# A change to a kernel

A Trainium2 kernel in raw Bass. Each change is traced through the code before it is run; then its result is given, and at the end why.

## The inputs

From the reference program:

~~~python
kernel_name = 'mk_gps_d1_gnn_r8_a1f707'
~~~

The reference program's inputs, by name, type and shape:

~~~text
x: float32 [1250, 512]
src: int32 [40000]
dst: int32 [40000]
edge_attr_20: float32 [40000, 20]
edge_attr_3: float32 [40000, 3]
edge_weight: float32 [40000]
L0_gnn_W_in2f_s: float32 [128, 128]
L0_gnn_W_in2f_v: float32 [128, 128]
L0_gnn_Wf1: float32 [20, 128]
L0_gnn_bf1: float32 [128]
L0_gnn_Wf2: float32 [128, 768]
L0_gnn_bf2: float32 [768]
L0_gnn_W1_s: float32 [256, 128]
L0_gnn_W1_v: float32 [256, 128]
L0_gnn_W2_s: float32 [128, 128]
L0_gnn_W2_v: float32 [128, 128]
L0_mix_Wq: float32 [512, 512]
L0_mix_bq: float32 [512]
L0_mix_Wk: float32 [512, 512]
L0_mix_bk: float32 [512]
L0_mix_Wv: float32 [512, 512]
L0_mix_bv: float32 [512]
L0_mix_Wo: float32 [512, 512]
L0_mix_bo: float32 [512]
L0_mix_gamma: float32 [512]
L0_mix_beta: float32 [512]
L0_ffn_router_w: float32 [8, 512]
L0_ffn_w_gate: float32 [8, 512, 1024]
L0_ffn_w_up: float32 [8, 512, 1024]
L0_ffn_w_down: float32 [8, 1024, 512]
~~~

## The kernel

This version passes the check below. Parts that the changes do not touch are left out, as marked.

~~~python
from contextlib import ExitStack
import concourse.bass as bass
from concourse import mybir
import numpy as np
F32 = mybir.dt.float32
BF16 = mybir.dt.bfloat16
I32 = mybir.dt.int32
U32 = mybir.dt.uint32
ALU = mybir.AluOpType
ACT = mybir.ActivationFunctionType
AX = mybir.AxisListType
P = 128
# ... lines 13 to 20 left out
EK = EF + 1
assert 0 < ELAST < P and EK <= EC
QC = 4
NQ = -(-EK // QC)
FG = 4
GC = FG * QC
NF = -(-NQ // FG)
# ... lines 28 to 30 left out
NB = NG * TS
# ... lines 32 to 47 left out
REC = 32
RC, RONE, RY = 20, 21, 24
RO, RDST, RECW = P, 2 * P, 2 * P + 4
NT = E // P + 1 + NB + 1
RUNS = ((P, 32), (32, 8), (8, 2), (2, 1))
ZI = len(RUNS)
assert all((NB + (q == RUNS[0][1])) * (w // q - 1) + (q == RUNS[0][1]) <= P for w, q in RUNS)
H = 8
EX, HID = 8, 1024
# ... lines 57 to 70 left out
C_REV = C_IOTA + NB
C_ONE = C_REV + EX
C_TILE = C_ONE + P
C_RANK = C_TILE + SCOLS
NKEEP = C_RANK + P
C_TRI2 = NKEEP
C_PICK = C_TRI2 + P
C_REACH = C_PICK + ZI * NB
C_INV = C_REACH + ZI
C_OWN = C_INV + ZI
C_MASK = C_OWN + ZI
C_SEL = C_MASK + ZI
C_COL = C_SEL + NB
C_DUMP = C_COL + P + NB - 1
NCONST = C_DUMP + NBLK + 1
def constants():
# ... lines 87 to 91 left out
    c[:, C_ONE:C_ONE + P] = 1.0
    c[:, C_TILE:C_RANK] = np.arange(P)[:, None] + P * np.arange(SCOLS)
    c[:, C_RANK:NKEEP] = 1 + np.arange(P)
# ... lines 95 to 98 left out
    pick = c[:, C_PICK:C_REACH].reshape(P, ZI, NB)
    for d, (w, q) in enumerate(RUNS):
# ... lines 101 to 104 left out
        c[:, C_REACH + d] = np.where(used, (k + 1) * q, 1)
        c[:, C_OWN + d] = np.where(used, -(k + 1), 0)
        c[:, C_INV + d] = 1.0 / q
        c[:, C_MASK + d] = np.full(P, w - 1, np.int32).view(np.float32)
        if d == 0:
            first = (p >= NB * m) & (p < NB * m + P // q)
            c[first, C_REACH], c[first, C_OWN] = 0, p[first] - NB * m
# ... lines 112 to 125 left out
def gps_layer(nc, t, out):
    ctx = ExitStack()
    with ctx:
# ... lines 129 to 138 left out
        bank = [psum[:, i * 512:(i + 1) * 512] for i in range(8)]
        const = sb("const", [P, NKEEP])
        ident = const[:, C_ID:C_ID + P]
# ... lines 142 to 146 left out
        st_group = sb("st_group", [1, SCOLS * P // (NS // TS), 8], I32)
        scratch = sb("scratch", [P, TS * SCOLS * P])
        st_tile = scratch[0:1, :].bitcast(I32).rearrange("p (s j) -> p s j", j=TS)
        passes = sb("passes", [1, 1], I32)
        perm = sb("perm", [1, NB], I32)
        pair = sb("pair", [P, 2, NC_, 2])
        slot_f = sb("slot_f", [P, 2, NC_])
        slots = sb("slots", [P, 2, NC_], I32)
        tok_b = sb("tok_b", [P, NC_, 2], BF16)
        starts = sb("starts", [1, 2 * EX + 1], I32)
# ... lines 157 to 176 left out
        load_c = sem("load_c")
# ... lines 178 to 184 left out
        with ExitStack() as inner:
            def sbi(name, shape, dt=F32):
                return inner.enter_context(nc.sbuf_tensor(name, shape, dt))
            to_i = sbi("to_i", [P, EK], I32)
            sconst = sbi("sconst", [P, NCONST - NKEEP])
            at_i = sbi("at_i", [P, EK], I32)
            at_f = sbi("at_f", [P, EK])
            bk = sbi("bk", [P, EK], BF16)
            from_i = sbi("from_i", [P, EK], I32)
# ... lines 194 to 196 left out
            base_i = at_i
            base = sbi("base", [P, EK], BF16)
            place_f = sbi("place_f", [P, 2, EK])
            place = sbi("place", [P, EK], I32)
            tri_b, sel_b, col_b = sbi("tri_b", [P, P], BF16), sbi("sel_b", [P, NB], BF16), sbi("col_b", [P, P + NB - 1], BF16)
            cnt_i, nt, off, end = sbi("edges_i", [P, 1], I32), sbi("nt", [P, 1]), sbi("off", [P, 1]), sbi("end", [P, 1])
            diag = sbi("diag", [P // 2, 3, NB])
            picked = sbi("picked", [P, ZI, NB])
            tail, tail_r, no_run = sbi("tail", [P, ZI]), sbi("tail_r", [P, ZI]), sbi("no_run", [P, ZI])
            tail_i, rest_i, zero_at = sbi("tail_i", [P, ZI], I32), sbi("rest_i", [P, ZI], I32), sbi("zero_at", [P, ZI], I32)
# ... lines 207 to 218 left out
            raw = sbi("raw", [P, 2, GC, REC])
# ... lines 220 to 245 left out
            member_s, cast_s, once_mm, counted, based, diag_s = (sem(n_) for n_ in (
                "member_done", "constants_cast", "single_mm", "tiles_counted", "bases_done", "diagonals"))
            COUNTS, TILE_STARTS, ROWS, SORTED, TABLES_A, TABLES = 1, 2, 3, 4, 5, 6
            pos_mm, pos_read, placed_cols, zero_idx, zeros_made, zeroed = (sem(n_) for n_ in (
                "positions_mm", "positions_read", "places_done", "zero_rows_found", "tail_zeros", "tail_zeros_out"))
            raw_in = [sem("edges_in0"), sem("edges_in1")]
            cleared, wf1_clear, one_done, raw_turned, f_done, sq_done, inv_len, cc_done= (sem(n_) for n_ in (
# ... lines 253 to 272 left out
            CC, MM = 64, 5
# ... lines 274 to 295 left out
            assert max(OFFS_AT) < NQ
# ... lines 297 to 300 left out
            assert PROJ_END <= NQ
            if True:
                @block.sync
                def _(sp):
# ... lines 305 to 311 left out
                    sp.dma_start(sconst[:], t["consts"][:, NKEEP:]).then_inc(load_c, 16)
                    sp.dma_start(const[:], t["consts"][:, 0:NKEEP]).then_inc(load_c, 16)
                    def edges(g):
                        c0, n_ = g * GC, min(GC, EF - g * GC)
                        sp.dma_start(raw[:, g % 2, 0:n_, :], rows_[0:P * EF, :].rearrange("(p t) r -> p t r", t=EF)[:, c0:c0 + n_, :]).then_inc(raw_in[g % 2], 16)
                        if c0 + n_ == EF:
                            sp.dma_start(raw[:ELAST, g % 2, n_, :], rows_[P * EF:E, :]).then_inc(raw_in[g % 2], 16)
# ... lines 319 to 322 left out
                    for j in range(QC):
                        sp.dma_start(wf1[j * W:j * W + R, j * P:(j + 1) * P], t["L0_gnn_Wf1"]).then_inc(load_f, 16)
                        sp.dma_start(wf1[j * W + RONE:j * W + RONE + 1, j * P:(j + 1) * P], t["bf1"].rearrange("p o -> o p")).then_inc(load_f, 16)
# ... lines 326 to 332 left out
                    for u in range(NQ):
# ... lines 334 to 338 left out
                        if u == KEYS_IN:
                            sp.wait_ge(quad_mm, u)
                            sp.dma_start(wk[:], t["wk"]).then_inc(load_m, 16)
                            sp.dma_start(wv[:], t["wv"]).then_inc(load_m, 16)
                            for i, n in enumerate(("bk", "bv", "bo", "gamma", "beta")):
                                sp.dma_start(rows[:, i, :], t[n].to_broadcast([P, D])).then_inc(load_m, 16)
                        if u == ZEROS_OUT:
                            sp.wait_ge(quad_mm, u)
                            sp.dma_start(z_rows[N:N + P, :], zeros[:, 0:D]).then_inc(zeros_out, 16)
                            sp.dma_start(acc[N:N + P, :], zeros[:, 0:D]).then_inc(zeros_out, 16)
                            sp.wait_ge(dump_made, 1)
                            sp.dma_start(slot_list.rearrange("(p b) o -> p (b o)", p=P), dump[:].rearrange("p b o -> p (b o)")).then_inc(zeros_out, 16)
                        if u == QUERIES_IN:
                            sp.wait_ge(quad_mm, u)
                            sp.dma_start(bq[:], t["bq"]).then_inc(load_q, 16)
                            sp.dma_start(wq[:], t["wq"]).then_inc(load_q, 16)
                            sp.dma_start(wo[:], t["wo"]).then_inc(load_q, 16)
                            sp.dma_start(bias[:], t["bf2"].to_broadcast([P, D])).then_inc(load_w, 16)
                            sp.dma_start(wf2[:], t["wf2"]).then_inc(load_w, 16)
                            sp.dma_start(w1[:, 0:2, :], t["w1s"]).then_inc(load_w, 16)
                            sp.dma_start(w1[:, 2:4, :], t["w1v"]).then_inc(load_w, 16)
                            sp.dma_start(w2[:, 0, :], t["L0_gnn_W2_s"]).then_inc(load_w, 16)
                            sp.dma_start(w2[:, 1, :], t["L0_gnn_W2_v"]).then_inc(load_w, 16)
                            sp.dma_start(routw[:], t["routw"]).then_inc(load_w, 16)
                            for i, j, d0, p0, m in ROUT_PARTS:
                                sp.dma_start(rout_v[d0:d0 + m, i, :], t["routw"][p0:p0 + 3 * m - 2:3, j, :]).then_inc(load_w, 16)
                        if u - 2 in TURN_AT:
                            c = TURN_AT[u - 2]
                            sp.wait_ge(table_copied, c + 1)
                            sp.dma_start(table[c * CR:(c + 1) * CR, :], tab[:CR, c % 2, :]).then_inc(table_out[c % 2], 16)
                    sp.wait_ge(load_e, 16 * 2)
                    sp.wait_ge(load_w, 16 * (9 + len(ROUT_PARTS)))
                    sp.wait_ge(load_m, 16 * 7)
                    sp.wait_ge(load_q, 16 * 3)
                    for i in range(2):
                        sp.wait_ge(table_out[i], 16 * (NC_ // 2))
                @block.gpsimd
# ... lines 376 to 381 stand in the diff
                    found = Chain(pool, zero_idx)
                    found.n = 1
                    found(nc.gpsimd.tensor_copy(tail_r[:], rest_i[:]))
                    found(nc.gpsimd.tensor_tensor(tail[:], tail[:], tail_r[:], ALU.add))
                    found(nc.gpsimd.tensor_tensor(tail[:], tail[:], k(C_INV), ALU.mult))
                    found(nc.gpsimd.tensor_tensor(tail[:], tail[:], k(C_OWN), ALU.add))
                    found(nc.gpsimd.tensor_scalar(no_run[:], no_run[:], float(1 << 17), None, ALU.mult))
                    found(nc.gpsimd.tensor_tensor(tail[:], no_run[:], tail[:], ALU.add))
                    found(nc.gpsimd.tensor_copy(zero_at[:], tail[:]))
                    pool.wait_ge(zeros_made, 2)
                    for d, (_, q) in enumerate(RUNS):
                        nc.gpsimd.indirect_dma_start(out=edge_list.rearrange("(g a) r -> g (a r)", a=q),
                                                     out_offset=bass.IndirectOffsetOnAxis(ap=zero_at[:, d:d + 1].bitcast(U32), axis=0),
                                                     in_=zeros[:, 0:q * RECW], in_offset=None, bounds_check=NT * P // q - 1, oob_is_err=False).then_inc(zeroed, 16)
                    for u in range(NQ):
                        if u == 0:
                            pool.wait_ge(placed_cols, 1)
                        if u == CC // QC:
                            pool.wait_ge(placed_cols, 2)
                        pool.wait_ge(x_read, u + 1)
                        for j in range(min(QC, EK - u * QC)):
                            c = u * QC + j
                            n_ = P if c < EF else ELAST
                            nc.gpsimd.indirect_dma_start(
                                out=edge_list, out_offset=bass.IndirectOffsetOnAxis(ap=place[:n_, c:c + 1].bitcast(U32), axis=0),
                                in_=rec[:n_, u % 3, j, :], in_offset=None).then_inc(placed[u % 3], 16)
                @block.tensor
                def _(pe):
                    def quad(u):
                        g = u // FG
                        pe.wait_ge(f_done, g + 1)
                        k_ = W * min(QC, EK - u * QC)
                        if u == 0:
                            pe.wait_ge(load_f, 16 * 2 * QC)
                        if u >= 2:
                            pe.wait_ge(x_read, u - 1)
                        nc.tensor.matmul(HP[u % 2][:, 0:k_ * P // W], fT[:k_, g % 2, u % FG, :], wf1[:k_, 0:k_ * P // W], start=True, stop=True).then_inc(quad_mm, 1)
                    def turn_edges(g):
                        pe.wait_ge(one_done, g + 1)
                        if g >= 1:
                            pe.wait_ge(f_done, g)
                        for i in range(min(FG, NQ - g * FG)):
                            n_ = min(QC, EK - (g * FG + i) * QC)
                            ins = nc.tensor.transpose(TQ[:W * n_, i * P:(i + 1) * P], raw[:, g % 2, i * QC:i * QC + n_, :].rearrange("p t r -> p (t r)"), ident)
                        ins.then_inc(raw_turned, 1)
                    def position(n_, b, c0, c1):
# ... lines 428 to 430 left out
                        nc.tensor.matmul(PB[n_ % RING][:, 0:c1 - c0], sel_b[:, b:b + 1].to_broadcast([P, P]), base[:, c0:c1],
                                         start=False, stop=True).then_inc(pos_mm, 1)
                    def turn_x(c):
# ... lines 434 to 438 left out
                        for j in range(DJ):
                            src = xn[:CR, c, 0:P] if j == 0 else xn[:CR, c, P + j - 1:D:3]
                            ins = nc.tensor.transpose(bank[c % 2][:, j * CR:(j + 1) * CR], src, const[:CR, C_ID:C_ID + CR])
# ... lines 442 to 502 left out
                    def turn_o(c):
# ... lines 504 to 508 left out
                        for j in range(DJ):
                            ins = nc.tensor.transpose(bank[2][:, j * CR:(j + 1) * CR], ao[:CR, c % 2, j * P:(j + 1) * P],
                                                      const[:CR, C_ID:C_ID + CR])
# ... lines 512 to 518 left out
                                                   start=(j == 0), stop=(j == DJ - 1))
                        ins.then_inc(p_mm, 1)
                    def fold(n_):
                        pe.wait_ge(w_scaled, n_ + 1)
                        if n_ == 0:
                            for k, w in enumerate((w1[:, 2, :], w1[:, 3, :], w2[:, 0, :])):
                                nc.tensor.transpose(bank[4][:, k * P:(k + 1) * P], w, ident)
                            for j in range(DJ):
                                ins = nc.tensor.matmul(bank[5][:, 0:EX], const[:, C_ONE:C_ONE + P], routw[:, j, :], start=(j == 0), stop=(j == DJ - 1))
                        elif n_ == 1:
                            for a in range(2):
                                nc.tensor.matmul(bank[4][:, a * P:(a + 1) * P], w1T[:, a * P:(a + 1) * P], w2[:, 1, :], start=True, stop=True)
                            nc.tensor.matmul(bank[5][:, 0:2 * P], w2[:, 1, :], w1T, start=True, stop=True)
                            ins = nc.tensor.matmul(bank[5][:, 2 * P:2 * P + EX], w2T, routw[:, 0, :], start=True, stop=True)
                        else:
                            for a in range(2):
                                ins = nc.tensor.matmul(bank[4][:, a * 3 * EX:(a + 1) * 3 * EX], w12T[:, a * P:(a + 1) * P],
                                                       rout_v[:].rearrange("p i e -> p (i e)"), start=True, stop=True)
                        ins.then_inc(once_mm, 1)
                    def turn_final(c):
                        pe.wait_ge(x_final, c + 1)
                        pe.wait_ge(o_turned, min(c + 2, NC_))
                        for j in range(DJ):
                            ins = nc.tensor.transpose(bank[2][:, j * CR:(j + 1) * CR], xrow[:CR, c, j * P:(j + 1) * P], const[:CR, C_ID:C_ID + CR])
                        ins.then_inc(x_turned, 1)
                    def final_logits(c):
                        pe.wait_ge(x_cols, c + 1)
                        pe.wait_ge(o_norm, min(c + 3, NC_))
                        for j in range(DJ):
                            ins = nc.tensor.matmul(bank[0][:CR, 132 + c * EX:132 + (c + 1) * EX], xc[:, c % 2, j, :], routw[:, j, :],
                                                   start=(j == 0), stop=(j == DJ - 1), skip_group_check=True)
                        ins.then_inc(x_turned, 1)
                    pe.wait_ge(cast_s, 1)
                    for b in range(NB):
# ... lines 553 to 569 stand in the diff
                        if u % FG == 2 and u // FG + 1 < NF:
                            turn_edges(u // FG + 1)
                        for b in POS_AT.get(u, ()):
                            position(NB + b, b, CC, EK)
                        if u == SORT_AT + 1:
                            pe.wait_ge(ranked, 1)
                            nc.tensor.matmul(bank[MM][:, 0:3 * NB], const[:P // 2, C_ONE:C_ONE + P], sorted_[:].rearrange("p a b -> p (a b)"),
                                             start=True, stop=True).then_inc(once_mm, 1)
                        if u == TABS_AT - 1:
                            pe.wait_ge(tabs_s, 1)
                            for k in (TS - 1, TS):
                                for j in range(SCOLS):
                                    ins = nc.tensor.matmul(TAB[k][0:1, j * P:(j + 1) * P], tb[:, k, j:j + 1], ident, start=True, stop=True)
                            ins.then_inc(once_mm, 1)
                        if u == TABS_AT:
                            pe.wait_ge(turned_copied, NC_)
                            pe.wait_ge(table_copied, NC_)
                            for k in range(TS - 1):
                                for j in range(SCOLS):
                                    ins = nc.tensor.matmul(TAB[k][0:1, j * P:(j + 1) * P], tb[:, k, j:j + 1], ident, start=True, stop=True)
                            ins.then_inc(once_mm, 1)
                        if u in TURN_AT:
                            turn_x(TURN_AT[u])
                        if u - 1 in TURN_AT:
                            table_rows(TURN_AT[u - 1])
                        if u in K_AT:
                            keys(K_AT[u])
                        if u in V_AT:
                            values(V_AT[u])
                            if V_AT[u]:
                                kv_sums(V_AT[u] - 1)
                        if u == KV_END:
                            kv_sums(NC_ - 1)
                        if u in Q_AT:
# ... lines 604 to 616 left out
                    for u in range(NQ, max(XLOG_AT) + 2):
# ... lines 618 to 622 left out
                def _(act):
                    alink = Chain(act, achain)
                    def lengths(g):
                        act.wait_ge(sq_done, g + 1)
                        alink(nc.scalar.activation(rn[:, g % 2, :], rn[:, g % 2, :], ACT.Ln))
                        nc.scalar.activation(rn[:, g % 2, :], rn[:, g % 2, :], ACT.Exp, scale=-0.5).then_inc(inv_len, 1)
                    def copy_edges(g):
                        act.wait_ge(raw_turned, g + 1)
                        if g >= 2:
                            act.wait_ge(quad_mm, (g - 1) * FG)
                        n_ = min(FG, NQ - g * FG)
                        if g == NF - 1:
                            nc.scalar.copy(fT[:W, g % 2, n_ - 1, :], TQ[:W, (n_ - 1) * P:n_ * P])
                            n_ -= 1
                        nc.scalar.copy(fT[:, g % 2, 0:n_, :], TQ[:, 0:n_ * P].rearrange("p (i e) -> p i e", e=P)).then_inc(f_done, 1)
                    def softplus(u):
                        n_ = P * min(QC, EK - u * QC)
                        x, l = HP[u % 2][:, 0:n_], soft[:, u % 2, 0:n_]
                        act.wait_ge(quad_mm, u + 1)
                        if u >= 2:
                            act.wait_ge(x_read, u - 1)
                        if u == 0:
                            act.wait_ge(wf1_clear, 1)
                        alink(nc.scalar.activation(l, x, ACT.Abs))
                        alink(nc.scalar.activation(l, l, ACT.Exp, scale=-1.0))
                        nc.scalar.activation(l, l, ACT.Ln, scale=0.5, bias=half[:, 0:1]).then_inc(quad_ln, 1)
                    def copy_x(c):
                        act.wait_ge(pe_s, c + 1)
                        if c == 0:
                            act.wait_ge(zeroed, 16 * ZI)
# ... lines 653 to 668 left out
                    def query_exp(i):
                        m, n0, nn = QS[i]
                        act.wait_ge(q_biased, i + 1)
                        if i < 2:
                            act.wait_ge(ks_rows, NC_)
                        else:
                            act.wait_ge(q_rows, i - 1)
                        e = qe[:, i % 2, 0:nn]
                        alink(nc.scalar.activation(e, qT[:, m, n0:n0 + nn], ACT.Relu, scale=-1.0))
                        nc.scalar.activation(e, e, ACT.Exp, scale=-1.0).then_inc(q_exp, 1)
                    def copy_o(c):
                        act.wait_ge(o_turn, c + 1)
                        if c >= 2:
                            act.wait_ge(p_mm, c - 1)
                        if c == 0:
                            act.wait_ge(kv_mm, NC_)
                        nc.scalar.copy(aoT[:, c % 2, :, :], bank[2][:, 0:DJ * CR].rearrange("p (j n) -> p j n", j=DJ)).then_inc(o_turned, 1)
                    def root(c):
                        r = rstd[:CR, c:c + 1]
                        act.wait_ge(mvar, c + 1)
                        alink(nc.scalar.activation(r, r, ACT.Ln))
                        nc.scalar.activation(r, r, ACT.Exp, scale=-0.5).then_inc(mroot, 1)
                    def copy_final(c):
                        act.wait_ge(x_turned, 2 * c + 1)
                        if c < 2:
                            act.wait_ge(q_rows, len(QS))
                        nc.scalar.copy(xc[:, c % 2], bank[2][:, 0:DJ * CR].rearrange("p (j n) -> p j n", j=DJ)).then_inc(x_cols, 1)
                    nc.scalar.preload_act_table_set("natural_log_exp_and_others")
                    act.wait_ge(load_c, 16 * 2)
                    nc.scalar.copy(col_b[:], sconst[:, C_COL - NKEEP:C_COL - NKEEP + P + NB - 1])
                    nc.scalar.copy(tri_b[:], const[:, C_TRI:C_TRI + P])
                    nc.scalar.copy(sel_b[:], sconst[:, C_SEL - NKEEP:C_SEL - NKEEP + NB]).then_inc(cast_s, 1)
                    act.wait_ge(wf1_clear, 1)
# ... lines 702 to 711 stand in the diff
                        if u % FG == 2 and u // FG + 1 < NF:
                            copy_edges(u // FG + 1)
                        if u == ROOT_AT:
                            act.wait_ge(var_ready, 1)
                            alink(nc.scalar.activation(rstd[:CR, :], rstd[:CR, :], ACT.Ln))
                            nc.scalar.activation(rstd[:CR, :], rstd[:CR, :], ACT.Exp, scale=-0.5).then_inc(root_done, 1)
                        if u in TURN_AT:
                            copy_x(TURN_AT[u])
                        if u - 1 in TURN_AT:
                            copy_table(TURN_AT[u - 1])
                        if u in K_AT:
                            key_exp(K_AT[u])
                        if u in Q_AT:
                            query_exp(Q_AT[u])
                        if u in PROJ_AT:
                            copy_o(PROJ_AT[u])
                        if u - 1 in PROJ_AT:
                            root(PROJ_AT[u - 1])
                        if u in OFFS_AT:
                            at_a.update(offsets(act, OFFS_AT[u]))
                        if u in XLOG_AT:
                            copy_final(XLOG_AT[u])
                    for u in range(NQ + 1, max(XLOG_AT) + 1):
                        if u in XLOG_AT:
                            copy_final(XLOG_AT[u])
                @block.vector
                def _(dve):
                    link = dve_chain.on(dve)
                    def weights_a(g):
# ... lines 741 to 747 stand in the diff
                        nc.vector.tensor_reduce(rn[:, g % 2, 0:n_], rsq[:, 0:n_], AX.X, ALU.add).then_inc(sq_done, 1)
                    def weights_b(g):
                        n_ = min(GC, EK - g * GC)
                        r = raw[:, g % 2, 0:n_]
                        if g >= 2:
                            dve.wait_ge(hot_done, (g - 1) * FG)
                        nc.vector.tensor_copy(cc[:, g % 2, 0:n_, 0], r[:, :, RC])
                        dve.wait_ge(inv_len, g + 1)
                        link(nc.vector.scalar_tensor_tensor(rc[:, 0:n_], rn[:, g % 2, 0:n_], Y1, r[:, :, RC], ALU.mult, ALU.mult))
                        nc.vector.tensor_tensor(cc[:, g % 2, 0:n_, 1:4], r[:, :, RY:RY + 3], rc[:, 0:n_].unsqueeze(2).to_broadcast([P, n_, 3]),
                                                ALU.mult).then_inc(cc_done, 1)
                    def equal(u):
                        iota = const[:, C_IOTA:C_IOTA + W].unsqueeze(1)
                        n_ = min(QC, EK - u * QC)
                        if u >= 2:
                            dve.wait_ge(hot_done, u - 1)
                        nc.vector.tensor_tensor(eq[:, u % 2, 0:n_], iota.to_broadcast([P, n_, W]),
                                                at_f[:, u * QC:u * QC + n_].unsqueeze(2).to_broadcast([P, n_, W]), ALU.is_equal).then_inc(eq_done, 1)
                    def record_known(u):
                        n_ = min(QC, EK - u * QC)
                        if u >= 3:
                            dve.wait_ge(placed[u % 3], 16 * QC * (u // 3))
                        r = rec[:, u % 3, 0:n_]
                        nc.vector.tensor_copy(r[:, :, RDST].bitcast(I32), from_i[:, u * QC:u * QC + n_])
                        dve.wait_ge(eq_done, u + 1)
                        if u % FG == 0:
                            dve.wait_ge(cc_done, u // FG + 1)
                        nc.vector.tensor_tensor(r[:, :, RO:RDST].rearrange("p j (v w) -> p j v w", v=4),
                                                eq[:, u % 2, 0:n_].unsqueeze(2).to_broadcast([P, n_, 4, W]),
                                                cc[:, u // FG % 2, u % FG * QC:u % FG * QC + n_, :].unsqueeze(3).to_broadcast([P, n_, 4, W]), ALU.mult).then_inc(hot_done, 1)
                    def record_hidden(u):
                        n_ = min(QC, EK - u * QC)
                        r = rec[:, u % 3, 0:n_]
# ... lines 781 to 790 left out
                    def ranks():
                        h_ = P // 2
                        iota = const[:h_, C_IOTA:C_IOTA + NB]
                        own = const[:h_, C_TILE:C_TILE + 1]
                        nc.vector.scalar_tensor_tensor(key_row[:], bank[MM][:h_, 328:328 + NB], float(P // 2), iota, ALU.mult, ALU.subtract)
                        link(nc.vector.scalar_tensor_tensor(key[:], nt[:h_], float(P // 2), own, ALU.mult, ALU.subtract))
                        link(nc.vector.tensor_scalar(beats[:], key_row[:], key[:, 0:1], None, ALU.is_gt))
                        link(nc.vector.tensor_reduce(rank[:], beats[:], AX.X, ALU.add))
# ... lines 799 to 802 left out
                    def tables_a():
                        dve.wait_ge(once_mm, SORTED)
                        link(nc.vector.tensor_copy(nrow[:].rearrange("p a b -> p (a b)"), bank[MM][:, 0:3 * NB]))
                        nc.vector.tensor_copy(perm[:], nrow[0:1, 2, :])
                        ng = nrow[:, 0, :].rearrange("p (g j) -> p g j", j=TS)
                        link(nc.vector.tensor_reduce(ns[:], ng, AX.X, ALU.max))
# ... lines 809 to 813 left out
                        link(nc.vector.tensor_tensor(tile1[:], ng, first[:].unsqueeze(2).to_broadcast([P, NG, TS]), ALU.add))
                        link(nc.vector.tensor_scalar(tile0[:].rearrange("p g j -> p (g j)"), nrow[:, 1, :], 1.0 / P, None, ALU.mult))
                        link(nc.vector.tensor_tensor(tile0[:], tile0[:], first[:].unsqueeze(2).to_broadcast([P, NG, TS]), ALU.subtract))
                        for j in range(SCOLS):
                            s = const[:, C_TILE + j:C_TILE + j + 1].to_broadcast([P, NG])
# ... lines 819 to 822 left out
                        link(nc.vector.tensor_reduce(tb[:, TS, :], past[:], AX.X, ALU.add))
                    def tables_b():
                        for j in range(SCOLS):
                            pick = inside[:, j, :].unsqueeze(1).to_broadcast([P, TS, NG])
                            link(nc.vector.tensor_tensor(spread[:], tile0[:].rearrange("p g j -> p j g"), pick, ALU.mult))
                            link(nc.vector.tensor_reduce(t_lo[:, j, :], spread[:], AX.X, ALU.add))
                            link(nc.vector.tensor_tensor(spread[:], tile1[:].rearrange("p g j -> p j g"), pick, ALU.mult))
                            link(nc.vector.tensor_reduce(t_hi[:, j, :], spread[:], AX.X, ALU.add))
                        s = const[:, C_TILE:C_TILE + SCOLS].unsqueeze(2).to_broadcast([P, SCOLS, TS])
# ... lines 832 to 868 left out
                    def normalise(c):
# ... lines 870 to 878 left out
                        for b in range(2):
                            o = bank[b][:CR, :].rearrange("p (g d) -> p g d", g=2)
                            for g in range(2):
                                h = 4 * b + 2 * g
                                ins = nc.vector.tensor_tensor(
                                    ao[:CR, c % 2, h * 64:(h + 2) * 64].rearrange("p (h d) -> p h d", h=2),
                                    o[:, g, 0:P].rearrange("p (h d) -> p h d", h=2),
                                    den[:CR, c % 2, h:h + 2].unsqueeze(2).to_broadcast([CR, 2, 64]), ALU.mult)
# ... lines 887 to 890 left out
                        dve.wait_ge(added_in, 2 * c + 2)
                        nc.vector.tensor_tensor(yy, bank[4 + c % 2][:CR, :], xn[:CR, c, :], ALU.add).then_inc(y_done, 1)
                        dve.wait_ge(y_done, c + 1)
                        link(nc.vector.bn_stats(stats[:CR, c, :], yy))
                        link(nc.vector.bn_aggr(mv[:CR, c, :], stats[:CR, c, :]))
                        nc.vector.tensor_scalar(rstd[:CR, c:c + 1], mv[:CR, c, 1:2], EPS, None, ALU.add).then_inc(mvar, 1)
                    def mixed(c):
                        yy = y[:CR, c % 2, :]
                        dve.wait_ge(mroot, c + 1)
                        link(nc.vector.tensor_scalar(yy, yy, mv[:CR, c, 0:1], rstd[:CR, c:c + 1], ALU.subtract, ALU.mult))
                        link(nc.vector.tensor_tensor(yy, yy, rows[:CR, 3, :], ALU.mult))
                        nc.vector.tensor_tensor(xrow[:CR, c, :], xrow[:CR, c, :], yy, ALU.add).then_inc(x_final, 1)
                    def keep_folded(n_):
                        dve.wait_ge(once_mm, TABLES + 1 + n_)
                        if n_ == 0:
                            nc.vector.tensor_copy(kt_[:, 0, 0:3 * P], bank[4][:, 0:3 * P])
                            for w, m in ((routw, DJ), (rout_v, 3)):
                                ins = nc.vector.scalar_tensor_tensor(w[:], bank[5][:, 0:EX].unsqueeze(1).to_broadcast([P, m, EX]), -1.0 / D, w[:], ALU.mult, ALU.add)
                        elif n_ == 1:
                            nc.vector.tensor_copy(w1[:, 2:4, :], bank[4][:, 0:2 * P].rearrange("p (a d) -> p a d", a=2))
                            nc.vector.tensor_copy(w12T, bank[5][:, 0:2 * P])
                            ins = nc.vector.tensor_copy(rout_s2[:], bank[5][:, 2 * P:2 * P + EX])
                        else:
                            ins = nc.vector.tensor_copy(rout_v2[:], bank[4][:, 0:6 * EX].rearrange("p (a i e) -> p a i e", a=2, i=3))
                        ins.then_inc(w_scaled, 1)
                    nc.vector.memset(to_i[:, EF:EK], 0).then_inc(cleared, 1)
                    nc.vector.memset(from_i[:, EF:EK], 0)
                    nc.vector.memset(raw[:], 1.0).then_inc(cleared, 1)
                    nc.vector.memset(rec[:, :, :, RDST:], 0.0)
                    link(nc.vector.memset(place_f[:], 0.0))
                    dve.wait_ge(load_s, 16 * 2)
                    link(nc.vector.tensor_scalar(at_i[:], to_i[:], float(DIV_M), None, ALU.mult))
                    link(nc.vector.tensor_scalar(at_i[:], at_i[:], DIV_S, None, ALU.arith_shift_right))
# ... lines 924 to 932 stand in the diff
                    weights_b(0)
                    dve.wait_ge(once_mm, COUNTS)
                    col = bank[MM][:, 0:EK]
                    link(nc.vector.tensor_tensor_scan(cum, col, place_f[:, 0, :], 0.0, ALU.add, ALU.max))
                    link(nc.vector.tensor_scalar(cnt_i[:], cum[:, EK - 1:EK], float(P - 1), None, ALU.add))
                    link(nc.vector.tensor_scalar(cnt_i[:], cnt_i[:], P.bit_length() - 1, None, ALU.arith_shift_right))
                    nc.vector.tensor_copy(nt[:], cnt_i[:]).then_inc(counted, 1)
                    record_known(0)
                    dve.wait_ge(once_mm, TILE_STARTS)
# ... lines 942 to 962 stand in the diff
                    for u in range(1, NQ + 1):
                        if u < NQ:
                            equal(u)
                        if u >= 2:
                            record_known(u - 1)
                            record_hidden(u - 1)
                        if u == 1:
                            link(nc.vector.memset(dump[:], 0.0))
                            nc.vector.tensor_copy(dump[:, :, 0].bitcast(I32), sconst[:, C_DUMP - NKEEP:C_DUMP - NKEEP + NBLK + 1]).then_inc(dump_made, 1)
                            weights_a(1)
                        if u % FG == 0 and u // FG + 1 < NF:
                            weights_a(u // FG + 1)
                        if u % FG == 2 and u // FG + 1 < NF:
                            weights_b(u // FG + 1)
                        for b in POS_AT.get(u, ()):
                            position(NB + b, b, CC, EK)
                        if u - 1 in POS_AT and u not in POS_AT:
                            dve.wait_ge(pos_read, 2 * NB)
                            nc.vector.tensor_tensor(place[:, CC:], place_f[:, 0, CC:], place_f[:, 1, CC:], ALU.add).then_inc(placed_cols, 1)
                        if u in STAT_AT:
                            if u == min(STAT_AT):
                                dve.wait_ge(load_x, 16 * NC_)
                            for c in STAT_AT[u]:
                                ins = nc.vector.bn_stats(stats[:CR, c, :], xrow[:CR, c, :])
                            link(ins)
                        if u == ROOT_AT:
                            for c in range(NC_):
                                ins = nc.vector.bn_aggr(mv[:CR, c, :], stats[:CR, c, :])
                            link(ins)
                            nc.vector.tensor_scalar(rstd[:CR, :], mv[:CR, :, 1], EPS, None, ALU.add).then_inc(var_ready, 1)
                            link(nc.vector.memset(kvb[:], 0.0))
                            link(nc.vector.memset(vs[:], 1.0))
                        if u in NORM_AT:
                            dve.wait_ge(root_done, 1)
                            dve.wait_ge(zeroed, 16 * ZI)
# ... lines 998 to 1006 left out
                        if u == TABS_AT - 1:
                            dve.wait_ge(once_mm, TABLES_A)
                            nc.vector.tensor_copy(st_tile[:, :, TS - 1], TAB[TS - 1][0:1, 0:SCOLS * P])
                            nc.vector.tensor_scalar(st_group[:, :, 0:NS // TS], TAB[TS][0:1, 0:SCOLS * P].rearrange("p (i u) -> p i u", u=NS // TS), float(NG - 1), None, ALU.min)
                        if u == TABS_AT:
                            dve.wait_ge(once_mm, TABLES)
# ... lines 1013 to 1054 left out
        with ExitStack() as agg_ctx:
            agg = shared[:, 0:NG * 8 * P].rearrange("p (g c) -> p g c", g=NG)
            with ExitStack() as edge_ctx:
# ... lines 1058 to 1074 left out
                if True:
                    @block.sync
                    def _(sp):
                        sp.wait_ge(tabs_done, 1)
                        n = n_passes(sp)
                        def numbers(st):
                            return read_row(sp, scratch[0:1, :].bitcast(I32)[:, bass.ds(st * TS, TS)], 0, NT - 1)
# ... lines 1082 to 1091 left out
                        sp.wait_ge(zeroed, 16 * ZI)
                        for i in range(3):
                            sp.wait_ge(placed[i], 16 * sum(min(QC, EK - u * QC) for u in range(i, NQ, 3)))
# ... lines 1095 to 1157 left out
                    def _(dve):
                        n = n_passes(dve)
                        def messages(k, q, st, landed):
# ... lines 1161 to 1164 left out
                            nc.vector.tensor_tensor(m[:, 0:8:7, :], g[:, 0:P].unsqueeze(1).to_broadcast([P, 2, P]),
                                                    w[:, 0:2 * P].rearrange("p (a f) -> p a f", a=2), ALU.mult).then_inc(made, 1)
                            nc.vector.tensor_tensor(m[:, 1:7, :].rearrange("p (a i) f -> p a i f", a=2),
                                                    g[:, P:D].rearrange("p (i f) -> p i f", i=3).unsqueeze(1).to_broadcast([P, 2, 3, P]),
                                                    w[:, 2 * P:4 * P].rearrange("p (a f) -> p a f", a=2).unsqueeze(2).to_broadcast([P, 2, 3, P]),
# ... lines 1170 to 1293 left out
            with ExitStack() as node_ctx:
# ... lines 1295 to 1307 left out
                cnt_i = sbn("cnt_i", [P, EX], I32)
# ... lines 1309 to 1313 left out
                tok = sbn("tok", [P, NC_], I32)
                tok_2 = sbn("tok_2", [P, NC_, 2], I32)
# ... lines 1316 to 1325 left out
                if True:
# ... lines 1327 to 1338 left out
                    def _(pe):
# ... lines 1340 to 1366 left out
                        nc.tensor.matmul(bank[5][:, 0:NC_ * EX], const[:CR, C_ONE:C_ONE + P], by_e, start=True, stop=True).then_inc(p_mm2, 1)
                        nc.tensor.matmul(bank[7][:CR, 0:NC_ * EX], const[:CR, C_TRI:C_TRI + CR], by_e, start=True, stop=True).then_inc(p_mm2, 1)
# ... lines 1369 to 1409 left out
                    def _(dve):
# ... lines 1411 to 1416 left out
                        nc.vector.tensor_scalar(tok_2[:CR, :, 0], tok[:CR, :], 0xFFE0, None, ALU.bitwise_and)
                        link(nc.vector.tensor_scalar(tok_2[:CR, :, 1], tok[:CR, :], 0x1F, None, ALU.bitwise_and))
                        nc.vector.tensor_copy(tok_b[:CR], tok_2[:CR])
                        for k in range(2):
                            nc.vector.tensor_copy(pair[:CR, k, :, 0].bitcast(I32), tok[:CR, :])
# ... lines 1422 to 1443 left out
                        rev = const[:CR, C_REV:C_REV + EX].unsqueeze(1).to_broadcast(R_)
                        def first_max(lg_, m, k):
                            link(nc.vector.tensor_reduce(m[:CR, :], lg_, AX.X, ALU.max))
                            link(nc.vector.tensor_tensor(t1[:CR], lg_, m[:CR, :].unsqueeze(2).to_broadcast(R_), ALU.is_equal))
                            link(nc.vector.tensor_tensor(t2[:CR], t1[:CR], rev, ALU.mult))
                            link(nc.vector.tensor_reduce(mx[:CR, :], t2[:CR], AX.X, ALU.max))
                            link(nc.vector.tensor_tensor(oh[:CR, k], t2[:CR], mx[:CR, :].unsqueeze(2).to_broadcast(R_), ALU.is_equal))
# ... lines 1451 to 1467 left out
                        link(nc.vector.tensor_scalar(cnt_i[:], cnt_i[:], 1, None, ALU.bitwise_and))
# ... lines 1469 to 1483 left out
                        each = lambda a: a.unsqueeze(1).to_broadcast(R_)
                        link(nc.vector.tensor_tensor(pos[:CR], pos[:CR], each(before[:CR, 0:NC_ * EX:NC_]), ALU.subtract))
                        nc.vector.scalar_tensor_tensor(pos_2[:CR], each(off_e[:CR, :]), float(BLK), pos[:CR], ALU.mult, ALU.add)
                        nc.vector.scalar_tensor_tensor(t1[:CR], pos[:CR], 1.0 / HALF, each(low[:CR, :]), ALU.mult, ALU.is_lt)
# ... lines 1488 to 1490 left out
                        link(nc.vector.tensor_tensor(prod[:CR], oh[:CR], pos[:CR].unsqueeze(1).to_broadcast([CR, 2, NC_, EX]), ALU.mult))
                        link(nc.vector.tensor_reduce(slot_f[:CR], prod[:CR], AX.X, ALU.add))
# ... lines 1493 to 1497 left out
        with ExitStack() as inner:
# ... lines 1499 to 1502 left out
            first_ids = sbi("first_ids", [P, 2], I32)
# ... lines 1504 to 1523 left out
            if True:
# ... lines 1525 to 1682 left out
                def _(dve):
# ... lines 1684 to 1694 left out
                    def picks(n_):
                        for h_ in range(2):
                            c0, c1 = h_ * NC_ // 2, (h_ + 1) * NC_ // 2
                            R_ = [CR, c1 - c0, P]
                            nc.vector.tensor_tensor(pick[:CR, n_, c0:c1, :], const[:CR, C_RANK:C_RANK + P].unsqueeze(1).to_broadcast(R_),
                                                    rank_in[:CR, n_, c0:c1].unsqueeze(2).to_broadcast(R_), ALU.is_equal).then_inc(picked_s, 1)
# ... lines 1701 to 1786 left out
~~~

## The check

Each version is built for the chip and then run in the instruction-level simulator with its race detector on. The run must end, and the outputs must be finite and agree with the reference within bounds. A version can fail by a data race, a semaphore race, a deadlock, NaN or inf, wrong values, a read of memory that it has not written, or a refusal by the build. The simulator fills memory that was never written with NaN and refuses most reads of bytes that still belong to an earlier tile.

## Change 1, to the kernel above

~~~diff
--- before.py
+++ after.py
@@ -376,6 +376,8 @@
                 def _(pool):
                     nc.gpsimd.memset(half[:], 0.5)
                     nc.gpsimd.memset(wf1[:], 0.0).then_inc(wf1_clear, 1)
+                    pool.wait_ge(raw_in[0], 16)
+                    nc.gpsimd.memset(raw[:, 0, :, RONE], 1.0).then_inc(one_done, 1)
                     k = lambda at: sconst[:, at - NKEEP:at - NKEEP + ZI]
                     pool.wait_ge(load_c, 16 * 2)
                     pool.wait_ge(zero_idx, 1)
@@ -553,17 +555,19 @@
                         pe.wait_ge(member_s, b + 1)
                         ins = nc.tensor.matmul(bank[MM][:, 0:EK], col_b[:, NB - 1 - b:NB - 1 - b + P], member[:, b, :],
                                                start=(b == 0), stop=(b == NB - 1))
+                        if b == NB // 2:
+                            turn_edges(0)
                     ins.then_inc(once_mm, 1)
+                    quad(0)
                     pe.wait_ge(counted, 1)
                     nc.tensor.matmul(bank[MM][:, 320:321], sconst[:, C_TRI2 - NKEEP:C_TRI2 - NKEEP + P], nt[:], start=True, stop=True).then_inc(once_mm, 1)
-                    pe.wait_ge(diag_s, 1)
-                    nc.tensor.matmul(bank[MM][:, 328:328 + 3 * NB], const[:P // 2, C_ONE:C_ONE + P], diag[:].rearrange("p a b -> p (a b)"),
-                                     start=True, stop=True).then_inc(once_mm, 1)
-                    turn_edges(0)
-                    quad(0)
                     pe.wait_ge(based, 1)
                     for b in range(NB):
                         position(b, b, 0, CC)
+                        if b == 1:
+                            pe.wait_ge(diag_s, 1)
+                            nc.tensor.matmul(bank[MM][:, 328:328 + 3 * NB], const[:P // 2, C_ONE:C_ONE + P], diag[:].rearrange("p a b -> p (a b)"),
+                                             start=True, stop=True).then_inc(once_mm, 1)
                     for u in range(NQ):
                         if u:
                             quad(u)
@@ -702,10 +706,12 @@
                     for k in range(2):
                         z0, z1 = k * RUNS[0][1] * RECW // 2, (k + 1) * RUNS[0][1] * RECW // 2
                         nc.scalar.activation(zeros[:, z0:z1], half[:, 0:1].to_broadcast([P, z1 - z0]), ACT.Copy, scale=0.0).then_inc(zeros_made, 1)
-                    lengths(0)
-                    copy_edges(0)
+                        if k == 0:
+                            copy_edges(0)
+                            lengths(0)
+                    softplus(0)
                     for u in range(NQ + 1):
-                        if u < NQ:
+                        if 0 < u < NQ:
                             softplus(u)
                         if u % FG == 1 and u // FG + 1 < NF:
                             lengths(u // FG + 1)
@@ -741,7 +747,8 @@
                         n_ = min(GC, EK - g * GC)
                         dve.wait_ge(raw_in[g % 2], 16 * (g // 2 + 1) + (16 if g == NF - 1 else 0))
                         r = raw[:, g % 2]
-                        nc.vector.memset(r[:, 0:n_, RONE], 1.0).then_inc(one_done, 1)
+                        if g >= 1:
+                            nc.vector.memset(r[:, 0:n_, RONE], 1.0).then_inc(one_done, 1)
                         if g >= 2:
                             dve.wait_ge(cc_done, g - 1)
                         link(nc.vector.tensor_tensor(rsq[:, 0:n_], r[:, 0:n_, RY:RY + 3], r[:, 0:n_, RY:RY + 3], ALU.mult))
@@ -924,9 +931,10 @@
                     link(nc.vector.scalar_tensor_tensor(bk[:], at_i[:], float(-NB), to_i[:], ALU.mult, ALU.add))
                     link(nc.vector.memset(bk[ELAST:, EF:EK], -1.0))
                     for b in range(NB):
+                        if b == NB - 4:
+                            weights_a(0)
                         nc.vector.tensor_scalar(member[:, b, :], bk[:], float(b), None, ALU.is_equal).then_inc(member_s, 1)
-                    nc.vector.tensor_copy(at_f[:], at_i[:])
-                    weights_a(0)
+                    link(nc.vector.tensor_copy(at_f[:], at_i[:]))
                     dve.wait_ge(load_e, 16 * 2)
                     dve.wait_ge(load_c, 16 * 2)
                     equal(0)
@@ -942,21 +950,22 @@
                     link(nc.vector.tensor_scalar(off[:], bank[MM][:, 320:321], float(P), float(P), ALU.mult, ALU.add))
                     nc.vector.tensor_tensor(end[:], off[:], cum[:, EK - 1:EK], ALU.add)
                     link(nc.vector.scalar_tensor_tensor(base_i[:], cum[:], off[:, 0:1], col, ALU.add, ALU.subtract))
+                    nc.vector.tensor_scalar(base_i[:P // 2], base_i[:P // 2], 0xFF00, None, ALU.bitwise_and)
+                    link(nc.vector.tensor_scalar(base_i[P // 2:], base_i[P // 2:], 0xFF, None, ALU.bitwise_and))
+                    nc.vector.tensor_copy(base[:], base_i[:]).then_inc(based, 1)
                     for k, v in enumerate((nt, off, end)):
                         ins = nc.vector.tensor_scalar(diag[:, k, :], const[:P // 2, C_ID:C_ID + NB], v[:P // 2, 0:1], None, ALU.mult)
                     ins.then_inc(diag_s, 1)
-                    nc.vector.tensor_scalar(base_i[:P // 2], base_i[:P // 2], 0xFF00, None, ALU.bitwise_and)
-                    link(nc.vector.tensor_scalar(base_i[P // 2:], base_i[P // 2:], 0xFF, None, ALU.bitwise_and))
-                    nc.vector.tensor_copy(base[:], base_i[:]).then_inc(based, 1)
-                    dve.wait_ge(once_mm, ROWS)
-                    er_ = bank[MM][:, 328 + 2 * NB:328 + 3 * NB].unsqueeze(1).to_broadcast([P, ZI, NB])
-                    link(nc.vector.tensor_tensor(picked[:], sconst[:, C_PICK - NKEEP:C_PICK - NKEEP + ZI * NB].rearrange("p (d b) -> p d b", b=NB), er_, ALU.mult))
-                    link(nc.vector.tensor_reduce(tail[:], picked[:], AX.X, ALU.add))
-                    link(nc.vector.tensor_scalar(tail_i[:], tail[:], -1.0, None, ALU.mult))
-                    link(nc.vector.tensor_tensor(rest_i[:], tail_i[:], sconst[:, C_MASK - NKEEP:C_MASK - NKEEP + ZI].bitcast(I32), ALU.bitwise_and))
-                    nc.vector.tensor_tensor(no_run[:], rest_i[:], sconst[:, C_REACH - NKEEP:C_REACH - NKEEP + ZI], ALU.is_lt).then_inc(zero_idx, 1)
                     for b in range(NB):
                         position(b, b, 0, CC)
+                        if b == 4:
+                            dve.wait_ge(once_mm, ROWS)
+                            er_ = bank[MM][:, 328 + 2 * NB:328 + 3 * NB].unsqueeze(1).to_broadcast([P, ZI, NB])
+                            link(nc.vector.tensor_tensor(picked[:], sconst[:, C_PICK - NKEEP:C_PICK - NKEEP + ZI * NB].rearrange("p (d b) -> p d b", b=NB), er_, ALU.mult))
+                            link(nc.vector.tensor_reduce(tail[:], picked[:], AX.X, ALU.add))
+                            link(nc.vector.tensor_scalar(tail_i[:], tail[:], -1.0, None, ALU.mult))
+                            link(nc.vector.tensor_tensor(rest_i[:], tail_i[:], sconst[:, C_MASK - NKEEP:C_MASK - NKEEP + ZI].bitcast(I32), ALU.bitwise_and))
+                            nc.vector.tensor_tensor(no_run[:], rest_i[:], sconst[:, C_REACH - NKEEP:C_REACH - NKEEP + ZI], ALU.is_lt).then_inc(zero_idx, 1)
                     dve.wait_ge(pos_read, NB)
                     nc.vector.tensor_tensor(place[:, 0:CC], place_f[:, 0, 0:CC], place_f[:, 1, 0:CC], ALU.add).then_inc(placed_cols, 1)
                     record_hidden(0)
~~~

### Trace

1. The diff in order.
 - Pool: waits `raw_in[0]` at 16, memsets `raw[:, 0, :, RONE]`, increments `one_done`.
 - PE: `turn_edges(0)` moves inside the member loop at `b == NB // 2`; `quad(0)` moves before the `counted` wait; the diagonal matmul into `bank[MM][:, 328:]` moves after `position(1, ...)`.
 - ACT: `copy_edges(0)` then `lengths(0)` run between the two halves of `zeros`; `softplus(0)` is hoisted and the loop skips u = 0.
 - DVE: `weights_a` memsets RONE only for g >= 1; `weights_a(0)` moves to `b == NB - 4`; the `at_f` copy gains a link.
 - DVE: `base` and `based` precede `diag` and `diag_s`; the tail block moves after `position(4, ...)`.

2. Pool memset: who wrote those bytes, and who shares them? DVE fills `raw[:]` and increments `cleared`; `edges(0)` writes slot 0 and increments `raw_in[0]` by 16. Pool waits for the full 16, which the Trainium skill's DMA page gives as the value at which all data has landed. The operand is SBUF fp32, 128 partitions by 16 elements at a stride of 32, legal for GpSimd. The old memset covered `0:n_` with n_ = GC = 16 for g = 0, so the extent is unchanged. DVE meanwhile reads `RY:RY + 3` (24 to 26) and RC (20); Pool writes column 21. No byte overlaps.

3. Can `one_done` be met by the wrong engine's increment? PE needs `one_done >= 1` for g = 0, and DVE's first increment is now in `weights_a(1)`, at u = 1 of its loop. Before that DVE issues `record_hidden(0)`, whose body is left out; its job is to consume the output of `softplus(0)`. The printed chain behind that output is `quad_ln`, `quad_mm >= 1`, `f_done >= 1`, `raw_turned >= 1`, `one_done >= 1`. A nearer printed chain exists too: `weights_b(0)` waits `inv_len >= 1`; ACT now issues `lengths(0)` after `copy_edges(0)`, which waits `raw_turned >= 1`, which follows PE's wait on `one_done`. So DVE cannot reach its increment before Pool's has been seen. For `one_done >= 2` both increments are needed.

4. Can `raw_in[0]` reach 32 while Pool still waits for 16? Only `edges(2)` adds to it. Its waits are left out, but it overwrites bytes that `turn_edges(0)` reads, so it needs `raw_turned`, behind Pool's memset. The same path orders Pool's write before that DMA. The printed lines give no contrary order.

5. PE transposes inside an open accumulation. Member matmuls use start at b = 0 and stop at b = NB - 1 in bank 5 (MM); at NB // 2 the transposes write TQ. Could TQ be bank 5? In the code before the change, `turn_edges(0)` followed the diagonal matmul, whose columns DVE read later for `er_` and `ranks()`. A TQ there would have destroyed them, as its 512 columns fill a bank. HP[0] is excluded likewise by `quad(0)`. The PSUM page in the Trainium skill limits a first matmul's clearing to its own bank, so the member sum survives. `ins` inside `turn_edges` is local, so `once_mm` still rides on the last member matmul.

6. Start-up waits, followed for a cycle. PE at NB // 2 has used `cast_s` and `member_s` = NB // 2 + 1, and needs `one_done` = 1. Pool has already released `wf1_clear`, and needs only `raw_in[0]`. DVE issued both `cleared` increments before its members. ACT issued `cast_s` earlier, then the first half of `zeros`, then waits `raw_turned` = 1, then `sq_done` = 1. DVE at NB - 4 waits only for `raw_in[0]`, so `sq_done` comes whatever PE does. After the last member DVE waits `inv_len` in `weights_b(0)`, which ACT gives after `raw_turned`; PE's transpose needs no later DVE step. No cycle.

7. `quad(0)` before `counted`: it needs `f_done` = 1 and `load_f` = 16 * 8. SP's weight loads need the wf1 clear, already done by Pool; lines 319 to 322 are left out and nothing printed ties them to `counted`. DVE reads bank 5 for the scan meanwhile; `quad(0)` writes HP[0], another bank. The tile-start matmul still waits for `counted`, which follows the scan.

8. ACT details. `fT` slot 0 is written first here, with no earlier reader. `half` is ordered by `act.wait_ge(wf1_clear, 1)` ahead of the block. `softplus(0)` comes after both halves of `zeros`, so orders derived through it still cover both. Pool waits `zeros_made` = 2 only after `zero_idx`. The loop condition `0 < u < NQ` runs each unit exactly once.

9. DVE member loop. `weights_a(0)` contains a link, which waits only for DVE's own instructions; `bk` was completed by a link before the loop. Removing `weights_a(0)` after the `at_f` copy would leave `equal(0)` reading a fresh `at_f`, the hazard the Vector page warns about; the new `link` on the copy closes it. `base_i` is `at_i`, and its overwrite also follows that link.

10. Base before diag. `off` is linked; `end` is followed by linked instructions before `diag` reads it. The two masks and the `base` copy keep their relative form. `nt`, `off` and `end` are not overwritten between.

11. Does the delayed diagonal matmul collide in bank 5? DVE's reads of `bank[MM]` (`col`, column 320) are before `based`, hence before `diag_s`. PE writes 328 onward only after `diag_s`, and DVE's next read of that bank waits `once_mm >= ROWS` = 3. PE increments in the order 1, 2, 3, unchanged. The next printed write to MM is behind `ranked`.

12. Could PB include bank 5? In the old order DVE read `er_` after `based`, while PE already ran positions 0 up to the ring's depth without a reader's release; a ring bank equal to 5 would have collided there. So the reordered positions 0 and 1 leave the bank alone.

13. Ring cycle with the diagonal in the middle. PE: positions 0 and 1, `diag_s`, matmul, positions 2 onward. DVE: `based`, `diag_s` with no wait between, positions 0 to 4, then ROWS. Even with a ring of one, position 1 waits for a read that DVE makes after `diag_s`. ROWS is issued before position 2, so DVE never waits for something behind its own read. Later positions resume once the tail block ends; the last leaves `pos_read` = NB as before.

14. Tail block: does b = 4 occur? Column layout allows it, and if NB were under 5 `zero_idx` would never come. The schedule's `weights_a(0)` at NB - 4 and the RUNS assert bound NB to 41 from above only; NB's value is left out. With nodes tiled 32 at a time (W = P // QC = 32) and three queues of work per group, a small NB is implausible. Pool's `found` chain starts at 1 after DVE's increment, so its order holds.

15. Weighing. The riskiest new access is Pool's write to `raw[:, 0, :, RONE]`, closed by `pool.wait_ge(raw_in[0], 16)` before it and `pe.wait_ge(one_done, g + 1)` after it. The moved diagonal matmul is closed by `diag_s` and ROWS. What remains rests on left-out lines: SP's refill waits and NB. The forecast is that this version passes.

Verdict before the run: it passes the check (chance of passing: 87 in 100).

### Result

The version passed the check.

## Why change 1 passed

A near version failed with a data race:

~~~text
RaceCondition: Single-core race (core 0)
READ(at_f) without proper synchronization with prior op WRITE(at_f) which is DVE instruction #52, but this READ is only synchronized with DVE instructions through #46.
Prior Instruction I-3992 : DVE TensorCopy out=[dt.float32@at_f_set:[[313, 128], [1, 313]]] in=[dt.int32@at_i_set:[[313, 128], [1, 313]]] 
Current Instruction I-3995 : DVE TensorTensor wait:S[load_c]>=32 out=[dt.float32@eq_set:[[256, 128], [1, 128]]] in=[dt.float32@const_set+256:[[563, 128], [0, 4], [1, 32]], dt.float32@at_f_set:[[313, 128], [1, 4], [0, 32]]] op=AluOpType.is_equal  update:S[equal_done]++1
~~~

From that version to this one:

~~~diff
--- before.py
+++ after.py
@@ -935,5 +935,5 @@
                             weights_a(0)
                         nc.vector.tensor_scalar(member[:, b, :], bk[:], float(b), None, ALU.is_equal).then_inc(member_s, 1)
-                    nc.vector.tensor_copy(at_f[:], at_i[:])
+                    link(nc.vector.tensor_copy(at_f[:], at_i[:]))
                     dve.wait_ge(load_e, 16 * 2)
                     dve.wait_ge(load_c, 16 * 2)
@@ -959,5 +959,5 @@
                     for b in range(NB):
                         position(b, b, 0, CC)
-                        if b == 9:
+                        if b == 4:
                             dve.wait_ge(once_mm, ROWS)
                             er_ = bank[MM][:, 328 + 2 * NB:328 + 3 * NB].unsqueeze(1).to_broadcast([P, ZI, NB])
~~~

The easiest place to break was `at_f`. Before the change, `nc.vector.tensor_copy(at_f[:], at_i[:])` had no link, but `weights_a(0)` stood between it and `equal(0)`. That function contains a linked instruction, `link(nc.vector.tensor_tensor(rsq[:, 0:n_], ...))`, and its wait likely covered the copy too. The change moves `weights_a(0)` to `b == NB - 4`, ahead of the copy. The copy is now `link(nc.vector.tensor_copy(at_f[:], at_i[:]))`, so DVE waits for it before `equal(0)`.

The near version has the unlinked copy. Its message names TensorCopy I-3992, which writes `at_f`, and TensorTensor I-3995, which reads it. The write is DVE instruction #52, and the read is synchronized only through #46. The waits on `load_e` and `load_c` concern DMAs and do not order these two DVE instructions.

The deciding rule comes from the message and agrees with the Vector page of the Trainium skill: a read after a write on the Vector engine needs a wait or an explicit drain. The other differing line, `b == 9` against `b == 4`, does not touch `at_f`.

Two of the other moves have their main waits in the printed lines. Pool's RONE memset sits between `pool.wait_ge(raw_in[0], 16)` and `one_done`. The diagonal matmul sits between `diag_s` and `dve.wait_ge(once_mm, ROWS)`.

On a chip. No chip run of this version is shown, and a pass in the simulator leaves that open.

The trace in hindsight. The forecast was right, and step 9 decided it: it named the `at_f` hazard and the link that closes it.

Step 4's "Only `edges(2)` adds to it" is false. `edges(g)` uses `raw_in[g % 2]`, so every later even group adds; with the 313 columns in the message NF is 20, giving g = 2, 4, ... 18. The increment from 16 to 32 is still that of `edges(2)`.

Step 14's "bound NB to 41 from above only" is false. The assert gives at most 41, but `b == NB - 4` needs NB of at least 4, or `weights_a(0)` never runs. Its "three queues of work per group" is a guess.

The pass settles that NB is at least 5, since otherwise `zero_idx` is never incremented. Steps 3, 4, 7 and 12 rested partly on left-out lines.

To carry over. When a block containing linked instructions is moved away from between a write and a read on the Vector engine, check whether its waits were what ordered that pair, and whether the writer now has its own link.
